# Setup and ordering of the DRAM buffer that holds token rows sorted by expert

A Trainium2 kernel in raw Bass, reviewed for correctness before it was run.

## The reference

~~~python
import numpy as np
import jax
import jax.numpy as jnp
def _softmax(x, axis=-1):
    return jax.nn.softmax(x, axis=axis)
def _gelu(x):
    return jax.nn.gelu(x, approximate=True)
def _silu(x):
    return jax.nn.silu(x)
def _sigmoid(x):
    return jax.nn.sigmoid(x)
def _layernorm(x, axis=-1, eps=1e-05):
    m = jnp.mean(x, axis=axis, keepdims=True)
    v = jnp.var(x, axis=axis, keepdims=True)
    return (x - m) / jnp.sqrt(v + eps)
def _scatter_add(tgt, idx, src, axis=0):
    return tgt.at[idx].add(src)
def _segment_sum(src, seg, n):
    return jax.ops.segment_sum(src, seg, n)
kernel_name = 'mk_macaron_d1_jaxref_r8_79d78f'
def setup_inputs(seed: int=0):
    np.random.seed(seed)
    _w = jnp.asarray
    def _L0_attn_setup():
        import jax, jax.numpy as jnp
        import numpy as np
        LN_EPS = 1e-05
        def _linear(x, w, b):
            return x @ w.T + b
        def _layernorm(x, g, b):
            mu = jnp.mean(x, axis=-1, keepdims=True)
            var = jnp.var(x, axis=-1, keepdims=True)
            return (x - mu) * jax.lax.rsqrt(var + LN_EPS) * g + b
        def _depthwise_conv1d(x, w):
            xc = jnp.swapaxes(x, 1, 2)
            y = jax.lax.conv_general_dilated(xc, w, window_strides=(1,), padding=[(1, 1)], dimension_numbers=('NCH', 'OIH', 'NCH'), feature_group_count=w.shape[0])
            return jnp.swapaxes(y, 1, 2)
        def _ssm(x, A, B, C):
            bsz = x.shape[0]
            h0 = jnp.zeros((bsz, A.shape[0]), dtype=x.dtype)
            def step(h, xt):
                h = h @ A.T + xt @ B.T
                return (h, h @ C.T)
            _, ys = jax.lax.scan(step, h0, jnp.swapaxes(x, 0, 1))
            return jnp.swapaxes(ys, 0, 1)
        key = jax.random.key(seed)
        d_model, d_state, expand = (128, 64, 2)
        B, S = (4, 256)
        ks = jax.random.split(key, 16)
        sm = 1.0 / np.sqrt(d_model)
        inp = {'x': jax.random.normal(ks[0], (B, S, d_model), jnp.float32), 'w1_w': jax.random.normal(ks[1], (d_model, d_model), jnp.float32) * sm, 'w1_b': jnp.zeros((d_model,), jnp.float32), 'v1_w': jax.random.normal(ks[2], (d_model, d_model), jnp.float32) * sm, 'v1_b': jnp.zeros((d_model,), jnp.float32), 'w2_w': jax.random.normal(ks[3], (d_model, d_model), jnp.float32) * sm, 'w2_b': jnp.zeros((d_model,), jnp.float32), 'conv_w': jax.random.normal(ks[4], (d_model, 1, 3), jnp.float32) * (1.0 / np.sqrt(3.0)), 'A': jax.random.normal(ks[5], (d_state, d_state), jnp.float32) * 0.05, 'Bm': jax.random.normal(ks[6], (d_state, d_model), jnp.float32) * sm, 'Cm': jax.random.normal(ks[7], (d_model, d_state), jnp.float32) * (1.0 / np.sqrt(d_state)), 'ln1_g': jnp.ones((d_model,), jnp.float32), 'ln1_b': jnp.zeros((d_model,), jnp.float32), 'ln2_g': jnp.ones((d_model,), jnp.float32), 'ln2_b': jnp.zeros((d_model,), jnp.float32), 'ff1_w': jax.random.normal(ks[8], (expand * d_model, d_model), jnp.float32) * sm, 'ff1_b': jnp.zeros((expand * d_model,), jnp.float32), 'ff2_w': jax.random.normal(ks[9], (d_model, expand * d_model), jnp.float32) * (1.0 / np.sqrt(expand * d_model)), 'ff2_b': jnp.zeros((d_model,), jnp.float32)}
        return inp
    _L0_attn_in = _L0_attn_setup()
    def _L0_ffn_setup():
        import jax, jax.numpy as jnp
        import numpy as np
        B, S, DIM = (4, 256, 128)
        E, K, HID = (8, 2, 512)
        key = jax.random.key(seed)
        ks = jax.random.split(key, 8)
        init = lambda k, sh: jax.random.normal(k, sh, jnp.float32) * 0.02
        return {'x': jax.random.normal(ks[0], (B, S, DIM), jnp.float32), 'gate_w': init(ks[1], (DIM, E)), 'gate_b': jnp.zeros((E,), jnp.float32), 'w1': init(ks[2], (E, DIM, HID)), 'b1': jnp.zeros((E, HID), jnp.float32), 'w2': init(ks[3], (E, HID, DIM)), 'b2': jnp.zeros((E, DIM), jnp.float32), 'ws1': init(ks[4], (DIM, HID)), 'bs1': jnp.zeros((HID,), jnp.float32), 'ws2': init(ks[5], (HID, DIM)), 'bs2': jnp.zeros((DIM,), jnp.float32)}
    _L0_ffn_in = _L0_ffn_setup()
    _d = {'L0_attn_x': _L0_attn_in['x'], 'L0_attn_w1_w': _L0_attn_in['w1_w'], 'L0_attn_w1_b': _L0_attn_in['w1_b'], 'L0_attn_v1_w': _L0_attn_in['v1_w'], 'L0_attn_v1_b': _L0_attn_in['v1_b'], 'L0_attn_w2_w': _L0_attn_in['w2_w'], 'L0_attn_w2_b': _L0_attn_in['w2_b'], 'L0_attn_conv_w': _L0_attn_in['conv_w'], 'L0_attn_A': _L0_attn_in['A'], 'L0_attn_Bm': _L0_attn_in['Bm'], 'L0_attn_Cm': _L0_attn_in['Cm'], 'L0_attn_ln1_g': _L0_attn_in['ln1_g'], 'L0_attn_ln1_b': _L0_attn_in['ln1_b'], 'L0_attn_ln2_g': _L0_attn_in['ln2_g'], 'L0_attn_ln2_b': _L0_attn_in['ln2_b'], 'L0_attn_ff1_w': _L0_attn_in['ff1_w'], 'L0_attn_ff1_b': _L0_attn_in['ff1_b'], 'L0_attn_ff2_w': _L0_attn_in['ff2_w'], 'L0_attn_ff2_b': _L0_attn_in['ff2_b'], 'L0_ffn_gate_w': _L0_ffn_in['gate_w'], 'L0_ffn_gate_b': _L0_ffn_in['gate_b'], 'L0_ffn_w1': _L0_ffn_in['w1'], 'L0_ffn_b1': _L0_ffn_in['b1'], 'L0_ffn_w2': _L0_ffn_in['w2'], 'L0_ffn_b2': _L0_ffn_in['b2'], 'L0_ffn_ws1': _L0_ffn_in['ws1'], 'L0_ffn_bs1': _L0_ffn_in['bs1'], 'L0_ffn_ws2': _L0_ffn_in['ws2'], 'L0_ffn_bs2': _L0_ffn_in['bs2']}
    _x0 = _d['L0_attn_x']
    _d['L0_attn_x'] = jax.random.normal(jax.random.fold_in(jax.random.key(seed), 1), (8, 512, 128), dtype=_x0.dtype)
    del _x0
    return _d
def reference(L0_attn_x, L0_attn_w1_w, L0_attn_w1_b, L0_attn_v1_w, L0_attn_v1_b, L0_attn_w2_w, L0_attn_w2_b, L0_attn_conv_w, L0_attn_A, L0_attn_Bm, L0_attn_Cm, L0_attn_ln1_g, L0_attn_ln1_b, L0_attn_ln2_g, L0_attn_ln2_b, L0_attn_ff1_w, L0_attn_ff1_b, L0_attn_ff2_w, L0_attn_ff2_b, L0_ffn_gate_w, L0_ffn_gate_b, L0_ffn_w1, L0_ffn_b1, L0_ffn_w2, L0_ffn_b2, L0_ffn_ws1, L0_ffn_bs1, L0_ffn_ws2, L0_ffn_bs2):
    def _L0_attn_ref(x, w1_w, w1_b, v1_w, v1_b, w2_w, w2_b, conv_w, A, Bm, Cm, ln1_g, ln1_b, ln2_g, ln2_b, ff1_w, ff1_b, ff2_w, ff2_b):
        import jax, jax.numpy as jnp
        import numpy as np
        LN_EPS = 1e-05
        def _linear(x, w, b):
            return x @ w.T + b
        def _layernorm(x, g, b):
            mu = jnp.mean(x, axis=-1, keepdims=True)
            var = jnp.var(x, axis=-1, keepdims=True)
            return (x - mu) * jax.lax.rsqrt(var + LN_EPS) * g + b
        def _depthwise_conv1d(x, w):
            xc = jnp.swapaxes(x, 1, 2)
            y = jax.lax.conv_general_dilated(xc, w, window_strides=(1,), padding=[(1, 1)], dimension_numbers=('NCH', 'OIH', 'NCH'), feature_group_count=w.shape[0])
            return jnp.swapaxes(y, 1, 2)
        def _ssm(x, A, B, C):
            bsz = x.shape[0]
            h0 = jnp.zeros((bsz, A.shape[0]), dtype=x.dtype)
            def step(h, xt):
                h = h @ A.T + xt @ B.T
                return (h, h @ C.T)
            _, ys = jax.lax.scan(step, h0, jnp.swapaxes(x, 0, 1))
            return jnp.swapaxes(ys, 0, 1)
        residual = x
        h = _layernorm(x, ln1_g, ln1_b)
        x1 = _linear(h, w1_w, w1_b)
        xc = jax.nn.silu(_depthwise_conv1d(x1, conv_w))
        x_ssm = _ssm(xc, A, Bm, Cm)
        v = jax.nn.silu(_linear(h, v1_w, v1_b))
        h = _linear(x_ssm * v, w2_w, w2_b)
        x = h + residual
        residual = x
        h = _layernorm(x, ln2_g, ln2_b)
        h = _linear(jax.nn.gelu(_linear(h, ff1_w, ff1_b), approximate=False), ff2_w, ff2_b)
        return h + residual
    def _L0_ffn_ref(x, gate_w, gate_b, w1, b1, w2, b2, ws1, bs1, ws2, bs2):
        import jax, jax.numpy as jnp
        import numpy as np
        B, S, DIM = (4, 256, 128)
        E, K, HID = (8, 2, 512)
        orig_shape = x.shape
        xf = x.reshape(-1, DIM)
        logits = xf @ gate_w + gate_b
        top_w, top_i = jax.lax.top_k(logits, K)
        gw = jax.nn.softmax(top_w, axis=-1).astype(xf.dtype)
        combine = (gw[:, :, None] * jax.nn.one_hot(top_i, E, dtype=xf.dtype)).sum(axis=1)
        out = jnp.zeros_like(xf)
        for e in range(E):
            h = jax.nn.gelu(xf @ w1[e] + b1[e], approximate=False)
            out = out + combine[:, e:e + 1] * (h @ w2[e] + b2[e])
        shared = jax.nn.gelu(xf @ ws1 + bs1, approximate=False) @ ws2 + bs2
        return (out + shared).reshape(orig_shape)
    x = L0_attn_x
    x = x + 0.5 * _L0_ffn_ref(_layernorm(x, axis=-1), L0_ffn_gate_w, L0_ffn_gate_b, L0_ffn_w1, L0_ffn_b1, L0_ffn_w2, L0_ffn_b2, L0_ffn_ws1, L0_ffn_bs1, L0_ffn_ws2, L0_ffn_bs2)
    x = x + _L0_attn_ref(_layernorm(x, axis=-1), L0_attn_w1_w, L0_attn_w1_b, L0_attn_v1_w, L0_attn_v1_b, L0_attn_w2_w, L0_attn_w2_b, L0_attn_conv_w, L0_attn_A, L0_attn_Bm, L0_attn_Cm, L0_attn_ln1_g, L0_attn_ln1_b, L0_attn_ln2_g, L0_attn_ln2_b, L0_attn_ff1_w, L0_attn_ff1_b, L0_attn_ff2_w, L0_attn_ff2_b)
    x = x + 0.5 * _L0_ffn_ref(_layernorm(x, axis=-1), L0_ffn_gate_w, L0_ffn_gate_b, L0_ffn_w1, L0_ffn_b1, L0_ffn_w2, L0_ffn_b2, L0_ffn_ws1, L0_ffn_bs1, L0_ffn_ws2, L0_ffn_bs2)
    return x
_drawn_inputs = setup_inputs
def setup_inputs(seed=0):
    import zlib
    import numpy as np
    out = dict(_drawn_inputs(seed))
    spreads = {'L0_attn_w1_b': (0.0, 0.31),
     'L0_attn_v1_b': (0.0, 0.331),
     'L0_attn_w2_b': (0.0, 0.1),
     'L0_attn_ln1_g': (1.0, 0.2),
     'L0_attn_ln1_b': (0.0, 0.1),
     'L0_attn_ln2_g': (1.0, 0.2),
     'L0_attn_ln2_b': (0.0, 0.1),
     'L0_attn_ff1_b': (0.0, 0.1),
     'L0_attn_ff2_b': (0.0, 0.1),
     'L0_ffn_gate_b': (0.0, 0.1),
     'L0_ffn_b1': (0.0, 0.678),
     'L0_ffn_b2': (0.0, 0.1),
     'L0_ffn_bs1': (0.0, 0.501),
     'L0_ffn_bs2': (0.0, 0.1)}
    factors = {}
    for name, (base, spread) in spreads.items():
        noise = np.random.default_rng([zlib.crc32(name.encode()), seed]).standard_normal(out[name].shape)
        drawn = base * np.exp(spread * noise) if base else spread * noise
        out[name] = jnp.asarray(drawn.astype(out[name].dtype))
    for name, factor in factors.items():
        out[name] = (out[name] * factor).astype(out[name].dtype)
    return out
~~~

## The kernel before

This version passed the check below.

Parts that the change does not touch are left out, as marked.

~~~python
from contextlib import ExitStack
import numpy as np
import concourse.bass as bass
from concourse import mybir
F32 = mybir.dt.float32
F32R = mybir.dt.float32r
I32 = mybir.dt.int32
ALU = mybir.AluOpType
ACT = mybir.ActivationFunctionType
AX = mybir.AxisListType
P = 128
TW = 512
SUB = TW // P
BW = 256
SB = BW // P
EPS = 1e-5
NEG = -3.0e38
CH = 16
RSQRT_SEED = float(0x5F3759DF)
def macaron_kernel(nc, x, w1_w, w1_b, v1_w, v1_b, w2_w, w2_b, conv_w, A, Bm, Cm, ln1_g, ln1_b, ln2_g, ln2_b,
                   ff1_w, ff1_b, ff2_w, ff2_b, gate_w, gate_b, ew1, eb1, ew2, eb2, sw1, sb1, sw2, sb2, out):
    NB, TS, D = x.shape
    E, _, HID = ew1.shape
    HC = HID // P
    WC = HC * P
    NT = NB * TS // TW
    NS = NT * SUB
    HS = NS // 2
    NST = A.shape[0]
    HB = NT // 2
    HALF_BLOCKS = (2 * HS * P - E) // BW + E
    NBLK = 2 * HALF_BLOCKS
    SHBLK = NS // SB
# ... lines 34 to 47 left out
    xs_dram = nc.dram_tensor("sorted_x_dram", (NBLK * BW, D), F32).ap()
    ys_dram = nc.dram_tensor("sorted_y_dram", (NBLK * BW, D), F32).ap()
    with ExitStack() as ctx:
        def sb(name, shape, dt=F32, scope=ctx):
            return scope.enter_context(nc.sbuf_tensor(name, shape, dt))
        def sem(name):
            return ctx.enter_context(nc.semaphore(name))
        x_tok = sb("x_tok", [P, NS, D])
        W = sb("W", [P, E + 1, 4, WC], F32R)
        GB = sb("GB", [P, 2, HS, D])
        res_tok = GB[:, :, :, :].rearrange("p a s d -> p (a s) d")
        wstage = GB[:, 1].rearrange("p (u w) d -> p u (w d)", u=2)
        XA = sb("XA", [P, HS, D])
        XN = lambda i: XA[:, i, :] if i < HS else GB[:, 0, i - HS, :]
# ... lines 62 to 71 left out
        cw = sb("cw", [P, 3])
        zrow = sb("zrow", [P, D])
        gb = sb("gb", [P, E])
        gw = sb("gw", [P, E])
        rank = sb("rank", [P, E])
        starts = sb("starts", [P, HALF_BLOCKS])
        lt, ta, tb, sel1, sel2 = (sb(f"route_{k}", [P, NS, E]) for k in ("logit", "a", "b", "sel1", "sel2"))
        m1, m2, k1, k2, dd, ex, sm = (sb(f"route_{k}", [P, NS]) for k in ("m1", "m2", "k1", "k2", "d", "ex", "sum"))
# ... lines 80 to 83 left out
        ends = sb("ends", [P, 3, 2, E])
        cmp_ = sb("cmp", [1, 2, HALF_BLOCKS, E])
        eidf = sb("eidf", [1, NBLK])
        eid = sb("eid", [1, NBLK], I32)
# ... lines 88 to 90 left out
        with ExitStack() as phase:
# ... lines 92 to 95 left out
            hlo = sb("hlo", [P, 2, HC, BW], F32R, phase)
            xin = sb("xin", [P, 2, SB, D], F32, phase)
            xbhi = sb("xbhi", [P, 2, BW], F32R, phase)
            xblo = sb("xblo", [P, 2, BW], F32R, phase)
# ... lines 100 to 102 left out
            GBB = xfT[:, :].rearrange("p (k s d) -> p k s d", k=2, d=D)
# ... lines 104 to 116 left out
        H = [ctx.enter_context(nc.psum_tensor(f"H{c}", [P, TW], F32)) for c in range(HC)]
        Y = [ctx.enter_context(nc.psum_tensor(f"Y{c}", [P, TW], F32)) for c in range(2)]
        T = [ctx.enter_context(nc.psum_tensor(f"T{c}", [P, TW], F32)) for c in range(2)]
        TX, TY = T
# ... lines 121 to 125 left out
        s_wlo = sem("expert_weights_lo")
        s_zrow = sem("rows_zeroed")
        s_bord = sem("borders_zeroed")
        s_ld = sem("constants_loaded")
# ... lines 130 to 139 left out
        chain = [0]
        def link(ins):
            chain[0] += 1
            ins.then_inc(s_chain, 1)
            nc.vector.wait_ge(s_chain, chain[0])
        def count(ins):
            chain[0] += 1
            ins.then_inc(s_chain, 1)
        def need(eng, s, v):
            if not isinstance(v, int) or v > 0:
                eng.wait_ge(s, v)
        def hold(eng, s, v):
            if not isinstance(v, int) or v > 0:
                eng.wait_ge(s, v)
                eng.sem_inc(s_own, 1)
        def pairs(eng, body):
            body(0)
            with eng.Fori(1, NT // 2) as j:
                body(j)
        def pipeline(eng, n, step):
            for b in (-1, 0, 1):
                step(b, b % 2)
            inner = (n - 3) // 2
            with eng.Fori(1, 1 + inner) as j:
                for u in range(2):
                    step(j * 2 + u, u)
            for b in range(2 + 2 * inner, n + 2):
                step(b, b % 2)
        def exists(b, n):
            return not isinstance(b, int) or 0 <= b < n
        FN = ["nrm", "nrmT", "xfT", "gates", "m", "pre", "d", "ex", "pos", "sc0", "sc1",
              "ga0", "ga1", "ga2", "ga3", "gb0", "gb1", "gb2", "gb3", "x2", "comb"]
        FS = [{n: sem(f"ffn{f}_{n}") for n in FN} for f in range(2)]
        BN = ["TX", "xhi", "xlo", "w1", "w2", "up", "gelu", "hhi", "split", "y", "yT", "TY", "yo", "in0", "in1",
              "st0", "st1", "wl0", "wl1"]
        BS = [[{n: sem(f"ffn{f}_{k}_{n}") for n in BN if k == "routed" or n not in ("w1", "w2", "in0", "in1", "st0", "st1", "wl0", "wl1")}
               for k in ("shared", "routed")] for f in range(2)]
        GN = ["res", "nrm", "nrmT", "hT", "p1", "pv", "x1e", "vs", "c1", "c2", "cv", "xc", "pu", "ue", "sp", "sd", "hs", "py",
              "gm", "pw", "oe", "oT", "rd"]
        G = {n: sem(f"attn_{n}") for n in GN}
        KN = ["nrm", "nrmT", "hT", "f1", "ge", "f2", "oe", "oT", "xr", "xd"]
        K = {n: sem(f"ff_{n}") for n in KN}
        def slot(t):
            return bass.ds(t * SUB, SUB)
        def tile(t):
            return bass.ds(t * TW, TW)
        def ln(src, lo=0, hi=None):
            hi = NS if hi is None else hi
            TT, TS, STT = nc.vector.tensor_tensor, nc.vector.tensor_scalar, nc.vector.scalar_tensor_tensor
            r = slice(lo, hi)
            for i in range(lo, hi):
                nc.vector.bn_stats(stats[:, i, :], src(i)).then_inc(s_chain, 1)
            chain[0] += hi - lo
            nc.vector.wait_ge(s_chain, chain[0])
            count(TT(lnt[:, 0, r], stats[:, r, 1], stats[:, r, 4], ALU.add))
            count(TT(lnt[:, 1, r], stats[:, r, 1], stats[:, r, 4], ALU.subtract))
            link(TT(lnt[:, 2, r], stats[:, r, 2], stats[:, r, 5], ALU.add))
            count(TS(mean[:, r], lnt[:, 0, r], 0.5, None, ALU.mult))
            count(TT(lnt[:, 3, r], lnt[:, 1, r], lnt[:, 1, r], ALU.mult))
            link(TS(lnt[:, 4, r], lnt[:, 2, r], 1.0 / D, EPS, ALU.mult, ALU.add))
            link(STT(ve[:, r], lnt[:, 3, r], 0.25, lnt[:, 4, r], ALU.mult, ALU.add))
            y0, sq, vy = lnt[:, 0, r], lnt[:, 1, r], lnt[:, 2, r]
            link(TS(y0.bitcast(I32), ve[:, r].bitcast(I32), -0.5, RSQRT_SEED, ALU.mult, ALU.add))
            steps = 4
            for i in range(steps):
                link(TT(sq, y0, y0, ALU.mult))
                link(STT(vy, sq, -0.5, ve[:, r], ALU.mult, ALU.mult))
                link(STT(rstd[:, r] if i == steps - 1 else y0, vy, 1.5, y0, ALU.add, ALU.mult))
        def normalise(dst, src, t, done):
            for s in range(SUB):
                i = t * SUB + s
                ins = nc.vector.tensor_scalar(dst[:, s, :], src[:, i, :], mean[:, bass.ds(i, 1)],
                                              rstd[:, bass.ds(i, 1)], ALU.subtract, ALU.mult)
            ins.then_inc(done, 1)
        def transpose_tile(bank, src, done):
            for s in range(SUB):
                ins = nc.tensor.transpose(bank[:, s * P:(s + 1) * P], src(s), ident[:])
            ins.then_inc(done, 1)
        NE = E + 1
        def scattered(sp, f, h):
            sp.wait_ge(FS[f][f"sc{h}"], 16 * 2 * HS)
        def ffn_sp(f):
            sp, S = nc.sync, BS[f][1]
            def load(b, u):
                rows_in(b, u)
                if not isinstance(b, int) or b > 0:
                    w2_lo(b - 1, 1 - u)
            def rows_in(b, u):
                need(sp, S["TX"], b - 1)
                sp.dma_start(xin[:, u], xs_dram[bass.ds(b * BW, BW), :].rearrange("(s p) d -> p s d", p=P)
                             ).then_inc(S[f"in{u}"], 16)
            def w2_lo(b, u):
                e = sp.value_load(eid[0:1, bass.ds(b, 1)], min_val=1, max_val=E)
                need(sp, S["y"], b - 1)
                sp.dma_start(w2r[:, u, 1].bitcast(F32), W[:, e, 3].bitcast(F32)).then_inc(S[f"wl{u}"], 16)
            def span(lo, hi):
                while lo < hi and (lo < 2 or lo % 2):
                    load(lo, lo % 2)
                    lo += 1
                with sp.Fori(lo // 2, hi // 2) as j:
                    for u in range(2):
                        load(j * 2 + u, u)
                if hi % 2:
                    load(hi - 1, 0)
            sp.wait_ge(FS[f]["pos"], 2)
            scattered(sp, f, 0)
            span(0, HALF_BLOCKS)
            scattered(sp, f, 1)
            span(HALF_BLOCKS, NBLK)
            w2_lo(NBLK - 1, (NBLK - 1) % 2)
        def ffn_pool(f):
            pool, S, B = nc.gpsimd, FS[f], BS[f][1]
            def rows_of(h, k, s):
                return bass.IndirectOffsetOnAxis(posI[:, k, h * HS + s:h * HS + s + 1], 0)
            def scatter(h):
                pool.wait_ge(s_zrow, 16 * 2)
                if f:
                    pool.wait_ge(BS[0][1]["in0"], 16 * (NBLK // 2))
                    pool.wait_ge(BS[0][1]["in1"], 16 * (NBLK // 2))
                pool.wait_ge(S["nrm"], NS)
                pool.wait_ge(S["pos"], 1)
                for s in range(HS):
                    for k in range(2):
                        pool.indirect_dma_start(xs_dram[:, :], rows_of(h, k, s), XN(h * HS + s),
                                                None).then_inc(S[f"sc{h}"], 16)
            def gather(h):
                ends_ = (h + 1) * HALF_BLOCKS
                pool.wait_ge(B["st0"], 16 * ((ends_ + 1) // 2))
                pool.wait_ge(B["st1"], 16 * (ends_ // 2))
                for q in range(4):
                    for s in range(q * HS // 4, (q + 1) * HS // 4):
                        for k in range(2):
                            pool.indirect_dma_start((GB, GBB)[h][:, k, s, :], None, ys_dram[0:ends_ * BW, :],
                                                    rows_of(h, k, s)).then_inc(S[f"g{'ab'[h]}{q}"], 16)
            scatter(0)
            scatter(1)
            pool.wait_ge(S["sc1"], 16 * 2 * HS)
            gather(0)
            gather(1)
        def routed_act(f, S, shared, n):
            act = nc.scalar
            def step(b, u):
                v = 1 - u
                if exists(b + 1, n):
                    need(act, S["up"], b * HC if isinstance(b, int) else b * HC)
                    if shared:
                        hold(act, s_whi, 1)
                        nc.scalar.activation(xbhi[:, v], xfT[:, bass.ds((b + 1) * BW, BW)],
                                             ACT.Copy).then_inc(S["xhi"], 1)
                    else:
                        act.wait_ge(S["TX"], b + 2)
                        nc.scalar.activation(xbhi[:, v], TX[:, 0:BW], ACT.Copy).then_inc(S["xhi"], 1)
                if exists(b, n):
                    need(act, S["split"], b - 1)
                    e = None if shared else act.value_load(eid[0:1, bass.ds(b, 1)], min_val=1, max_val=E)
                    for c in range(HC):
                        hold(act, S["up"], b * HC + c + 1)
                        bias = col("b1", c) if shared else colv[:, bass.ds(e * HC + (cols["b1"] + c), 1)]
                        nc.scalar.activation(hf[:, u, c], H[c][:, 0:BW], ACT.Gelu, bias=bias).then_inc(S["gelu"], 1)
                if exists(b - 2, n) and not shared:
                    act.wait_ge(S["TY"], b - 1)
                    if not (isinstance(b, int) and b - 4 < 0):
                        act.wait_ge(S[f"st{u}"], st_count(b, u))
                    nc.scalar.activation(yo[:, u], TY[:, 0:BW], ACT.Copy).then_inc(S["yo"], 1)
                if exists(b - 1, n):
                    need(act, S["TY"], b - 2)
                    hold(act, S["y"], b)
                    if shared:
                        bias = col("b2")
                    else:
                        e2 = act.value_load(eid[0:1, bass.ds(b - 1, 1)], min_val=1, max_val=E)
                        bias = colv[:, bass.ds(e2 + cols["b2"], 1)]
                    nc.scalar.activation(yT[:, v], Y[v][:, 0:BW], ACT.Identity, bias=bias).then_inc(S["yT"], 1)
                if exists(b, n) and not shared:
                    hold(act, S["y"], b - 1)
                    nc.scalar.activation(w2r[:, u, 0], W[:, e, 2].bitcast(F32), ACT.Copy).then_inc(S["w2"], 1)
                if exists(b - 2, n) and not shared:
                    act.wait_ge(S["yo"], b - 1)
                    act.dma_start(ys_dram[bass.ds((b - 2) * BW, BW), :].rearrange("(s p) d -> p s d", p=P),
                                  yo[:, u].rearrange("p (s d) -> p s d", d=D)).then_inc(S[f"st{u}"], 16)
            pipeline(act, n, step)
        def st_count(b, u):
            return 16 * ((b - 4) // 2 + 1) if isinstance(b, int) else (b - (2 + u)) * 8
        def routed_dve(f, S, shared, n):
            dve = nc.vector
            TT = nc.vector.tensor_tensor
            def step(b, u):
                v = 1 - u
                if exists(b + 1, n):
                    if not shared:
                        e = dve.value_load(eid[0:1, bass.ds(b + 1, 1)], min_val=1, max_val=E)
                        need(dve, S["up"], b * HC)
                        nc.vector.tensor_copy(w1r[:, v].rearrange("p a w -> p (a w)"),
                                              W[:, e, 0:2].rearrange("p a w -> p (a w)").bitcast(F32)
                                              ).then_inc(S["w1"], 1)
                    else:
                        need(dve, S["up"], b * HC)
                    dve.wait_ge(S["xhi"], b + 2)
                    x32 = xfT[:, bass.ds((b + 1) * BW, BW)] if shared else TX[:, 0:BW]
                    TT(xblo[:, v], x32, xbhi[:, v].bitcast(F32), ALU.subtract).then_inc(S["xlo"], 1)
                if exists(b, n):
                    need(dve, S["y"], b - 1)
                    dve.wait_ge(S["gelu"], b * HC + HC)
                    nc.vector.tensor_copy(hhi[:, u], hf[:, u]).then_inc(S["hhi"], 1)
                if exists(b - 2, n) and shared:
                    dve.wait_ge(S["TY"], b - 1)
                    xs = x_tok[:, bass.ds((b - 2) * SB, SB), :]
                    nc.vector.scalar_tensor_tensor(xs, TY[:, 0:BW].rearrange("p (s d) -> p s d", d=D), 0.5, xs,
                                                   ALU.mult, ALU.add).then_inc(S["yo"], 1)
                if exists(b, n):
                    dve.wait_ge(S["hhi"], b + 1)
                    TT(hlo[:, u], hf[:, u], hhi[:, u].bitcast(F32), ALU.subtract).then_inc(S["split"], 1)
            pipeline(dve, n, step)
        def routed_pe(f, S, shared, n):
            pe = nc.tensor
            MM = nc.tensor.matmul
            def step(b, u):
                v = 1 - u
                if exists(b + 1, n) and not shared:
                    pe.wait_ge(S[f"in{v}"], 16 * ((b + 1) // 2 + 1) if isinstance(b, int) else (b + (3 - v)) * 8)
                    need(pe, S["xlo"], b + 1)
                    for s in range(SB):
                        ins = nc.tensor.transpose(TX[:, s * P:(s + 1) * P], xin[:, v, s, :], ident[:])
                    ins.then_inc(S["TX"], 1)
                if exists(b, n):
                    whi, wlo = (W[:, 0, 0], W[:, 0, 1]) if shared else (w1r[:, u, 0], w1r[:, u, 1])
                    pe.wait_ge(S["xlo"], b + 1)
                    if not shared:
                        pe.wait_ge(S["w1"], b + 1)
                    for c in range(HC):
                        need(pe, S["gelu"], (b - 1) * HC + c + 1)
# ... lines 371 to 374 left out
                if exists(b - 2, n):
                    pe.wait_ge(S["yT"], b - 1)
                    need(pe, S["yo"], b - 2)
                    for s in range(SB):
                        ins = nc.tensor.transpose(TY[:, s * P:(s + 1) * P], yT[:, u, s * P:(s + 1) * P], ident[:])
                    ins.then_inc(S["TY"], 1)
# ... lines 381 to 433 left out
        def route_dve(f):
            dve, S = nc.vector, FS[f]
            ex3 = lambda a: a.unsqueeze(2).to_broadcast([P, NS, E])
            tok3 = lambda a: a.unsqueeze(1).to_broadcast([P, NS, E])
            TT, TR, TS = nc.vector.tensor_tensor, nc.vector.tensor_reduce, nc.vector.tensor_scalar
            STT = nc.vector.scalar_tensor_tensor
# ... lines 440 to 481 left out
            count(TT(ends[:, 2, 0], ends[:, 1, 0], ends[:, 0, 0], ALU.subtract))
            count(STT(ends[:, 2, 1], ends[:, 1, 1], float(HALF_BLOCKS * BW), ends[:, 0, 1], ALU.add, ALU.subtract))
            link(TT(ta[:], tb[:], tot, ALU.subtract))
            link(TT(tb[:], ta[:], pre, ALU.add))
            link(TT(by_half(ta[:, :, :]), by_half(tb[:, :, :]), ends[:, 2].unsqueeze(2).to_broadcast([P, 2, HS, E]),
                    ALU.add))
            count(TT(tb[:], ta[:], sel1[:], ALU.mult))
# ... lines 489 to 492 left out
            NBH = [1, 2, HALF_BLOCKS, E]
            link(TT(cmp_[:], starts[0:1, :].unsqueeze(1).unsqueeze(3).to_broadcast(NBH),
                    ends[0:1, 1].unsqueeze(2).to_broadcast(NBH), ALU.is_ge))
            link(TR(eidf[:].rearrange("a (h b) -> a h b", h=2), cmp_[:], AX.X, ALU.add))
            TS(eid[:], eidf[:], float(E - 1), 1.0, ALU.min, ALU.add).then_inc(S["pos"], 1)
# ... lines 498 to 525 left out
        V = Vt[:, :].rearrange("p (b t) -> p b t", t=TW)
        BANKS = H
        def at(j, h):
            return j * 2 + h
        def sweeps():
            L = CH.bit_length() - 1
# ... lines 532 to 548 left out
        def attn_dve():
            dve = nc.vector
            TT, STT = nc.vector.tensor_tensor, nc.vector.scalar_tensor_tensor
# ... lines 552 to 591 left out
            for n, (_, _, dst, st, cnt) in enumerate(sweeps()):
                for b, nb in pieces(cnt):
                    dve.wait_ge(G["sp"], done + 1)
                    v = strided(b, nb, dst, st, cnt)
                    TT(v, v, BANKS[done % 4][:, 0:nb * cnt].rearrange("p (b c) -> p b c", c=cnt),
# ... lines 597 to 681 left out
                    need(act, K["oT"], t - 1)
                    nc.scalar.activation(ob[:, v], Y[v][:], ACT.Identity, bias=col("ff2_b")).then_inc(K["oe"], 1)
            pairs(act, feed)
        def attn_pe():
            pe = nc.tensor
            MM = nc.tensor.matmul
            def mix(j):
                for h in range(2):
                    k = j * 2 + h
                    pe.wait_ge(G["nrm"], k + 1)
                    need(pe, G["hT"], k - 1)
                    transpose_tile(T[h], lambda s: nrm[:, h, s, :], G["nrmT"])
                for h in range(2):
                    k = j * 2 + h
                    pe.wait_ge(G["hT"], k + 1)
                    need(pe, G["x1e"], k - 1)
                    MM(H[2 * h][:], wT[:, W1], hT[:, h], start=True, stop=True).then_inc(G["p1"], 1)
                    need(pe, G["vs"], k - 1)
                    MM(H[2 * h + 1][:], wT[:, V1], hT[:, h], start=True, stop=True).then_inc(G["pv"], 1)
                for h in range(2):
                    k = j * 2 + h
                    pe.wait_ge(G["xc"], k + 1)
                    need(pe, G["ue"], k - 1)
                    MM(Y[h][h * NST:(h + 1) * NST, :], wT[:, BM, 0:NST], xcb[:, h], start=True,
                       stop=True).then_inc(G["pu"], 1)
            pairs(pe, mix)
            pe.wait_ge(G["vs"], NT)
            done = 0
            pe.wait_ge(G["ue"], NT)
            for n, (l, src, _, st, cnt) in enumerate(sweeps()):
                if done:
                    pe.wait_ge(G["sd"], done)
                for b, nb in pieces(cnt):
                    MM(BANKS[done % 4][:, 0:nb * cnt].rearrange("p (b c) -> p b c", c=cnt), pwT[:, l],
                       strided(b, nb, src, st, cnt), start=True, stop=True).then_inc(G["sp"], 1)
                    done += 1
            pe.wait_ge(G["sd"], done)
            def gate(j):
                pe.wait_ge(G["hs"], j + 1)
                for h in range(2):
                    k = j * 2 + h
                    need(pe, G["gm"], k - 1)
                    hs = slice(h * NST, (h + 1) * NST)
                    MM(H[h][:], wT[hs, CM, :], hst[hs, :], start=True, stop=True).then_inc(G["py"], 1)
                for h in range(2):
                    k = j * 2 + h
                    pe.wait_ge(G["gm"], k + 1)
                    need(pe, G["oe"], k - 1)
                    MM(H[2 + h][:], wT[:, W2], cvb[:, h], start=True, stop=True).then_inc(G["pw"], 1)
                for h in range(2):
                    k = j * 2 + h
                    pe.wait_ge(G["oe"], k + 1)
                    need(pe, G["rd"], k - 1)
                    transpose_tile(T[h], lambda s: ob[:, h, s * P:(s + 1) * P], G["oT"])
            pairs(pe, gate)
            pe.wait_ge(G["rd"], NT)
            def feed(j):
                for v in range(2):
                    t = j * 2 + v
                    pe.wait_ge(K["nrm"], t + 1)
                    need(pe, K["xd"], t - 1)
                    transpose_tile(T[v], lambda s: nrm[:, v, s, :], K["nrmT"])
                for v in range(2):
                    t = j * 2 + v
                    pe.wait_ge(K["hT"], t + 1)
                    need(pe, K["ge"], (t - 1) * 2)
                    for c in range(2):
                        MM(H[2 * v + c][:], wT[:, F1 + c], hT[:, v], start=True, stop=True).then_inc(K["f1"], 1)
                for v in range(2):
                    t = j * 2 + v
                    need(pe, K["oe"], t - 1)
                    for c in range(2):
                        pe.wait_ge(K["ge"], t * 2 + c + 1)
                        ins = MM(Y[v][:], wT[:, F2 + c], gel[:, v, c], start=c == 0, stop=c == 1)
                    ins.then_inc(K["f2"], 1)
                for v in range(2):
                    t = j * 2 + v
                    pe.wait_ge(K["oe"], t + 1)
                    transpose_tile(T[v], lambda s: ob[:, v, s * P:(s + 1) * P], K["oT"])
            pairs(pe, feed)
        N_SW = sum(len(pieces(cnt)) for _, _, _, _, cnt in sweeps())
        stage = XA
        W1, V1, W2, F1, F2, BM, CM = 0, 1, 2, 3, 5, 7, 8
        loads = [(stage[:, W1], w1_w), (stage[:, V1], v1_w), (stage[:, W2], w2_w),
                 (stage[:, F1:F1 + 2], ff1_w.rearrange("(c p) d -> p c d", p=P)),
                 (stage[:, F2:F2 + 2], ff2_w.rearrange("p (c d) -> p c d", d=P)),
                 (stage[0:NST, BM], Bm), (stage[:, CM, 0:NST], Cm), (stage[:, CM, NST:P], Cm),
                 (cw[:], conv_w.rearrange("d a k -> d (a k)")), (gw[:], gate_w),
                 (gb[:], gate_b.rearrange("(a e) -> a e", a=1).to_broadcast([P, E]))]
        loads += [(rows[r:r + n, :], ap) for r, n, ap in row_loads]
        N_LD, N_BIG = len(loads), 8
        SQ = 9
        block = ctx.enter_context(nc.Block())
        def w_view(n, k):
            a = (sw1, sw2)[k] if n == 0 else (ew1, ew2)[k][n - 1]
            return a if k == 0 else a.rearrange("(c p) d -> p c d", p=P)
        @block.sync
        def _(sp):
            for dst, src in loads[:N_BIG]:
                sp.dma_start(dst, src).then_inc(s_ld, 16)
            for h in range(2):
                sl = slice(h * HS, (h + 1) * HS)
                sp.dma_start(x_tok[:, sl, :], x_view[:, sl, :]).then_inc(s_x[h], 16)
            for dst, src in loads[N_BIG:]:
                sp.dma_start(dst, src).then_inc(s_ld, 16)
            sp.wait_ge(s_zero, 2)
            for h in range(2):
                sp.dma_start(pw[h * NST:(h + 1) * NST, 0, h * NST:(h + 1) * NST], A).then_inc(s_abd, 16)
            for n in range(NE):
                if n >= 2:
                    sp.wait_ge(s_wlo, n - 1)
                for k in range(2):
                    dst = wstage[:, n % 2, k * WC:(k + 1) * WC]
                    dst = dst if k == 0 else dst.rearrange("p (c d) -> p c d", d=D)
                    sp.dma_start(dst, w_view(n, k)).then_inc(s_wst[n % 2], 16)
                if n in (1, 3):
                    h = n // 2
                    nr = HALF_BLOCKS * SB
                    sp.dma_start(xs_dram[h * nr * P:(h + 1) * nr * P, :].rearrange("(p n) d -> p n d", p=P),
                                 zrow[:, :].unsqueeze(1).to_broadcast([P, nr, P])).then_inc(s_zrow, 16)
            ffn_sp(0)
            ffn_sp(1)
            for h in range(2):
                for q in range(4):
                    sl = slice(h * HS + q * HS // 4, h * HS + (q + 1) * HS // 4)
                    sp.wait_ge(FS[1]["comb"], sl.stop)
                    sp.dma_start(out_view[:, sl, :], x_tok[:, sl, :]).then_inc(s_out, 16)
            sp.wait_ge(s_out, 16 * 8)
        @block.gpsimd
        def _(pool):
            pool.memset(pw[:, 0, :], 0.0).then_inc(s_zero, 1)
            pool.memset(zrow[:], 0.0).then_inc(s_zero, 1)
            pool.memset(ident[:], 0.0).then_inc(s_zero, 1)
            pool.memset(ones[:], 1.0).then_inc(s_zero, 1)
            pool.memset(before[:], 1.0).then_inc(s_zero, 1)
            for e in range(E):
                pool.memset(rank[:, e:e + 1], float(E - e)).then_inc(s_zero, 1)
            pool.iota(starts[:], [[BW, HALF_BLOCKS]], base=0, channel_multiplier=0,
                      allow_small_or_imprecise_dtypes=True).then_inc(s_zero, 1)
            pool.wait_ge(s_zero, 6 + E)
            nc.gpsimd.affine_select(out=ident[:], in_=ident[:], compare_op=ALU.not_equal, fill=1.0, base=0,
                                    pattern=[[-1, P]], channel_multiplier=1).then_inc(s_id, 1)
            nc.gpsimd.affine_select(out=before[:], in_=before[:], compare_op=ALU.is_gt, fill=0.0, base=0,
                                    pattern=[[1, P]], channel_multiplier=-1).then_inc(s_id, 1)
            for n in range(NE):
                pool.wait_ge(s_whi, n + 1)
                w4 = W[:, n].rearrange("p (k q) w -> p k q w", q=2)
                nc.gpsimd.tensor_tensor(w4[:, :, 1], wstage[:, n % 2].rearrange("p (k w) -> p k w", k=2),
                                        w4[:, :, 0].bitcast(F32), ALU.subtract).then_inc(s_wlo, 1)
            ffn_pool(0)
            attn_pool()
            ffn_pool(1)
        @block.scalar
        def _(act):
            for b in range(2):
                act.wait_ge(s_wT, b + 1)
                n = (4 if b == 0 else 3) * P + (0 if b == 0 else NST)
                nc.scalar.activation(wT[:, 4 * b:4 * b + 4].rearrange("p b d -> p (b d)")[:, 0:n], H[b][:, 0:n],
                                     ACT.Copy).then_inc(s_wc, 1)
            act.wait_ge(s_wT, 3)
            nc.scalar.activation(wT[:, CM], H[2][:, 0:P], ACT.Copy).then_inc(s_wc, 1)
            nc.scalar.activation(colv[:], H[2][:, P:P + n_rows], ACT.Copy).then_inc(s_wc, 1)
            nc.scalar.activation(pwT[:, 0], H[2][:, 2 * P:3 * P], ACT.Copy).then_inc(s_wc, 1)
            for l in range(1, SQ):
                act.wait_ge(s_pp, l)
                nc.scalar.activation(pw[:, l % 2], H[3][:, 0:P], ACT.Copy).then_inc(s_pw, 1)
                nc.scalar.activation(pwT[:, l], H[3][:, P:2 * P], ACT.Copy).then_inc(s_pw, 1)
            for n in range(NE):
                act.wait_ge(s_wst[n % 2], 32 * (n // 2 + 1))
                w4 = W[:, n].rearrange("p (k q) w -> p k q w", q=2)
                nc.scalar.activation(w4[:, :, 0], wstage[:, n % 2].rearrange("p (k w) -> p k w", k=2),
                                     ACT.Copy).then_inc(s_whi, 1)
                if n == 1:
                    prepare_act(0)
            softmax_act(0)
            ffn_act(0)
            attn_act()
            prepare_act(1)
            softmax_act(1)
            ffn_act(1)
        @block.vector
        def _(dve):
            ffn_dve(0)
            attn_dve()
            ffn_dve(1)
            combine(1, 0)
            combine(1, 1)
        @block.tensor
        def _(pe):
            pe.wait_ge(s_id, 2)
            pe.wait_ge(s_ld, 16 * N_LD)
            pe.wait_ge(s_abd, 32)
            TR = nc.tensor.transpose
            for b in range(7):
                ins = TR(H[b // 4][:, b % 4 * P:b % 4 * P + P], stage[:, b], ident[:])
                if b == 3:
                    ins.then_inc(s_wT, 1)
            TR(H[1][:, 3 * P:3 * P + NST], stage[0:NST, BM], ident[0:NST, 0:NST]).then_inc(s_wT, 1)
            TR(H[2][:, 0:P], stage[:, CM], ident[:])
            TR(H[2][:, P:P + n_rows], rows[0:n_rows, :], ident[0:n_rows, 0:n_rows])
            TR(H[2][:, 2 * P:3 * P], pw[:, 0], ident[:]).then_inc(s_wT, 1)
            pe.wait_ge(s_wc, 5)
            for l in range(1, SQ):
                if l > 1:
                    pe.wait_ge(s_pw, 2 * (l - 1))
                nc.tensor.matmul(H[3][:, 0:P], pwT[:, l - 1], pw[:, (l - 1) % 2], start=True, stop=True)
                nc.tensor.matmul(H[3][:, P:2 * P], pw[:, (l - 1) % 2], pwT[:, l - 1], start=True,
                                 stop=True).then_inc(s_pp, 1)
            pe.wait_ge(s_pw, 2 * (SQ - 1))
            ffn_pe(0)
            attn_pe()
            ffn_pe(1)
_INS = ['L0_attn_x', 'L0_attn_w1_w', 'L0_attn_w1_b', 'L0_attn_v1_w', 'L0_attn_v1_b', 'L0_attn_w2_w', 'L0_attn_w2_b',
        'L0_attn_conv_w', 'L0_attn_A', 'L0_attn_Bm', 'L0_attn_Cm', 'L0_attn_ln1_g', 'L0_attn_ln1_b', 'L0_attn_ln2_g',
        'L0_attn_ln2_b', 'L0_attn_ff1_w', 'L0_attn_ff1_b', 'L0_attn_ff2_w', 'L0_attn_ff2_b', 'L0_ffn_gate_w',
        'L0_ffn_gate_b', 'L0_ffn_w1', 'L0_ffn_b1', 'L0_ffn_w2', 'L0_ffn_b2', 'L0_ffn_ws1', 'L0_ffn_bs1', 'L0_ffn_ws2',
        'L0_ffn_bs2']
_OUTS = [((8, 512, 128), 'float32')]
def kernel(**inputs):
    import numpy as _np
    import concourse.bacc as _bacc
    from concourse import mybir as _mybir
    from concourse.bass_utils import run_bass_kernel_spmd as _run
    nc = _bacc.Bacc("TRN2", target_bir_lowering=False, num_devices=1)
    arrays, args = {}, []
    for name in _INS:
        a = _np.ascontiguousarray(inputs[name])
        arrays[f"in_{name}_dram"] = a
        args.append(nc.dram_tensor(f"in_{name}_dram", a.shape, _mybir.dt.from_np(a.dtype), kind="ExternalInput").ap())
    for i, (shape, dtype) in enumerate(_OUTS):
        dt = _mybir.dt.from_np(_np.dtype(dtype))
        args.append(nc.dram_tensor(f"out_{i}_dram", shape, dt, kind="ExternalOutput").ap())
    macaron_kernel(nc, *args)
    r = _run(nc, [arrays], core_ids=[0])
    got = tuple(r.results[0][f"out_{i}_dram"] for i in range(len(_OUTS)))
    return got[0]
~~~

## The change

The routed FFN scatters normalised token rows into `xs_dram`, grouped by expert in blocks of 256 rows, runs every block through its expert, and gathers back only the rows that belong to tokens. The change drops the two DMAs that filled `xs_dram` from `zrow` during setup, together with the pool engine's wait on `s_zrow`. Rows between the end of one expert's tokens and the next block boundary are never gathered, so their contents are not needed in the result. Setup then issues less DMA traffic, and the first scatter has one wait fewer.

~~~diff
--- before.py
+++ after.py
@@ -251,9 +251,8 @@
             pool, S, B = nc.gpsimd, FS[f], BS[f][1]
             def rows_of(h, k, s):
                 return bass.IndirectOffsetOnAxis(posI[:, k, h * HS + s:h * HS + s + 1], 0)
             def scatter(h):
-                pool.wait_ge(s_zrow, 16 * 2)
                 if f:
                     pool.wait_ge(BS[0][1]["in0"], 16 * (NBLK // 2))
                     pool.wait_ge(BS[0][1]["in1"], 16 * (NBLK // 2))
                 pool.wait_ge(S["nrm"], NS)
@@ -793,13 +792,8 @@
                 for k in range(2):
                     dst = wstage[:, n % 2, k * WC:(k + 1) * WC]
                     dst = dst if k == 0 else dst.rearrange("p (c d) -> p c d", d=D)
                     sp.dma_start(dst, w_view(n, k)).then_inc(s_wst[n % 2], 16)
-                if n in (1, 3):
-                    h = n // 2
-                    nr = HALF_BLOCKS * SB
-                    sp.dma_start(xs_dram[h * nr * P:(h + 1) * nr * P, :].rearrange("(p n) d -> p n d", p=P),
-                                 zrow[:, :].unsqueeze(1).to_broadcast([P, nr, P])).then_inc(s_zrow, 16)
             ffn_sp(0)
             ffn_sp(1)
             for h in range(2):
                 for q in range(4):
~~~

## The check

The check is the build for the chip, then a run in the instruction-level simulator with its race detector on. The run must end, and the outputs must be finite and agree with the reference within bounds. The ways it can end:

A. it passes
B. a data race: two accesses to the same memory (SBUF, PSUM or DRAM) that nothing orders, a PSUM bank conflict among them
C. a semaphore race: a wait that different increments can meet, or an increment or clear that is not ordered with a wait and can change what the wait sees
D. deadlock or hang: instructions wait on each other for ever, whether the build finds the cycle, the simulator stops, or the run times out
E. NaN or inf turns up in an output or on the way
F. wrong values: finite, but they differ from the reference by more than the check allows
G. a read of memory that was never written or still holds another tile's data, or an access out of bounds
H. the build refuses the kernel: no space, an operand or instruction that the hardware rules do not allow, or a check of the builder such as low-precision accumulation
I. the chip stops the program with an error

## The review, before the run

**Riskiest place: what `rows_in` now reads.** `xs_dram` is an internal DRAM tensor of `NBLK * BW` rows. With x of (8, 512, 128), NT = 8, NS = 32 and HS = 16. `HALF_BLOCKS = (2 * HS * P - E) // BW + E` gives 4088 // 256 + 8 = 23, so NBLK = 46 and each half owns 23 * 256 = 5888 rows.

The scatter writes HS * 2 * 128 = 4096 rows per half, each to its own position. That leaves 1792 rows per half, 3584 in all, with no writer in the first FFN. The removed DMAs were the only other writers shown. The first FFN has no earlier pass whose data could fill the gaps.

Those rows are all read. `span(0, HALF_BLOCKS)` and `span(HALF_BLOCKS, NBLK)` load every block whole with `sp.dma_start(xin[:, u], xs_dram[bass.ds(b * BW, BW), :]...)`. No length masks the tail of a block. Unused trailing blocks are not skipped either, because `eid` is clamped with `ALU.min` to a real expert and the block runs anyway. At least 1792 / 256 = 7 blocks' worth of unwritten rows per half reach `xin`, whatever the routing.

**What the unwritten rows do downstream.** The simulator holds NaN in unwritten memory, so `xin` receives NaN rows. PE transposes them with `nc.tensor.transpose(TX[...], xin[:, v, s, :], ident[:])`.

If the transpose is evaluated as a product with the identity, NaN * 0 spoils all 128 tokens of that sub-block, including real ones. If it moves data exactly, the NaN stays with the padding token through `xbhi`, `xblo`, `H`, `hf`, `Y`, `yT`, `TY` and `yo`, and lands in a row of `ys_dram` that no `posI` names.

The second case is the argument for the change. Even then, NaN passes through a DMA, ScalarE copies, a VectorE subtract, matmuls and Gelu. A check on intermediate values stops the run at the first of these. Nothing clamps or selects the NaN away before that point.

**Ordering after the removed wait.**
- The scatter's sources `XN` and `posI` are still covered by `pool.wait_ge(S["nrm"], NS)` and `pool.wait_ge(S["pos"], 1)`.
- The removed wait ordered the zero writes before the scatter writes. With the writer gone, that write/write pair is gone too.
- Reads follow the scatter through `scattered(sp, f, h)`, which waits for 16 * 2 * HS = 512. The 32 scatter DMAs per half add 16 each, so the counts match.
- In the second FFN the scatter waits for `in0` and `in1` at 16 * 23 = 368. Each gets 23 loads in the first FFN, so this is safe.
- Gather waits `st0` and `st1` at 16 * 12 and 16 * 11 for half 0, then 16 * 23 on each, which matches the block parity.

**Leftovers.** `zrow`, its memset and `s_zrow` remain. The memset still counts in `s_zero`, so `pool.wait_ge(s_zero, 6 + E)` and `sp.wait_ge(s_zero, 2)` keep their totals. No remaining visible line waits on `s_zrow`, so no hang appears.

**Staging and weights.** `wstage` reuse is still held by `sp.wait_ge(s_wlo, n - 1)`. The `s_wst` counts of 32 per expert do not change.

**Space, shapes and operands.** Nothing is added, so the build has no new reason to refuse the kernel.

**Least trust:** the `rows_in` load over padding rows. The fault is a read of never-written DRAM. The simulator represents such memory as NaN, so NaN on the way is the likelier first report, with an explicit uninitialised-read report next. A pass needs an exact transpose and no check on intermediates.

Chances: A 0.11, B 0.02, C 0.01, D 0.02, E 0.51, F 0.02, G 0.29, H 0.01, I 0.01.

Forecast: E.

## The result

The version produced NaN or inf.

~~~text
NonfiniteError: sorted_x_dram has 11776 nan elements, 35.9375%
~~~

## Why

**The fault.** The change removes the only visible writer that filled all of `xs_dram`: the two DMAs from `zrow` in the `if n in (1, 3):` branch. The remaining visible writer is the scatter, `pool.indirect_dma_start(xs_dram[:, :], rows_of(h, k, s), XN(h * HS + s), None)`. It writes only rows that belong to tokens.

Per half there are HS * 2 = 32 scatters of 128 rows, or 4096 rows. `HALF_BLOCKS` is 23, so a half owns 23 * 256 = 5888 rows, and 1792 of them have no writer.

`rows_in` does not know which rows are real. It loads every block whole: `sp.dma_start(xin[:, u], xs_dram[bass.ds(b * BW, BW), :]...)`, over `span(0, HALF_BLOCKS)` and then `span(HALF_BLOCKS, NBLK)`. The simulator fills unwritten memory with NaN, so a block that contains padding rows delivers NaN.

**The tool's number.** 11776 elements at 35.9375% gives a total of 32768, which is 256 * 128: one block of `BW` rows by `D` columns. 11776 / 128 = 92 rows. The access reported is therefore one block load, with 164 rows written and 92 never written. That fits the last, partly filled block of an expert. The tensor named is `sorted_x_dram`, the source of the load, so the run stopped at the DMA's read, before any transpose or matmul used the data.

**Order of events.** `ffn_sp(0)` waits for `scattered(sp, f, 0)`, 16 * 2 * 16 = 512, so every scatter of that half has landed. The NaN is not a row read too early; it is a row nobody writes. `span(0, HALF_BLOCKS)` comes first in code order. If half 0's positions stay in its own 23 blocks, as `gather(0)` with `ys_dram[0:ends_ * BW, :]` requires, its 1792 gaps must be met there, in the first FFN.

**Repair.** No repair is shown. The one with a run behind it is to put back both removed pieces, which is the earlier version, and that version passed the check. Nothing smaller or different was run.

- The two DMAs are the cure. They give every padding row a defined zero before the first load.
- The pool's `pool.wait_ge(s_zrow, 16 * 2)` belongs with them. Each DMA adds 16, so 32 means both have landed. It orders the zero writes before the scatter writes to the same DRAM rows. It also orders the zeros before the loads, through the scatter's completion and `scattered`.

This is a cure and not only a silencer: the blocks really are computed on those rows. In the second FFN nothing is zeroed again; padding rows then hold either zeros or finite rows left from the first FFN.

The leftover `zrow`, its memset and the `s_zero` counts have nothing to do with the fault.

**Not settled.** The message does not give the block's index. The run does not show whether NaN would have reached the final output: padding rows are not gathered, and the run stopped before that block was transposed.

## On a chip

On a chip the padding rows would hold whatever bytes lay in that DRAM, and blocks of them would be computed on. Finite leftovers whose results also stay finite should stay in rows that `rows_of` never gathers, by the code; NaN or inf patterns could do harm if the PE transpose, which the Trainium skill's page "TensorE: Matmul & The Clock Gate" describes as a matmul against the identity, spreads them to the other tokens of a 128-row group. Nothing shown settles what the DRAM would hold or how the transpose treats such values.

## The review in hindsight

The review forecast E and named the cause. The deciding step was to set rows written against rows read: "That leaves 1792 rows per half, 3584 in all, with no writer in the first FFN", followed by the observation that `rows_in` loads each block whole with no mask.

It also weighed the argument for the change, that padding rows are never gathered, and saw that it does not help if intermediates are checked: "A check on intermediate values stops the run at the first of these." The message confirms this. It names `sorted_x_dram`, and its numbers come to 92 NaN rows in one 256-row block, so the run stopped at the load itself. The question of how the transpose treats NaN was never reached.

The counts it gave for `sc`, `in0`, `in1`, `st0` and `st1` hold by the code; a run that stopped at a block load did not test them all.

## What to carry to other kernels

When a change removes an initial fill, count the rows the remaining writers cover and the rows the readers load; that a result is never gathered does not mean its input is never read. Scatter followed by whole-block loads leaves padding wherever groups are rounded up to blocks. A fill and the wait that orders it before later partial writes belong together; before removing the pair, check who reads the filled rows and what else the wait orders. When a tool gives a count and a percentage, divide them: the total gives the size of the access that was checked, which helps to find it, here one block of 256 by 128.
